# Attention phase: the tensor engine's schedule of ring units changes from a popped queue to a table of places, and constants are tidied

A Trainium2 kernel in raw Bass, reviewed for correctness before it was run.

## The reference

~~~python
import numpy as np
import jax
import jax.numpy as jnp
def _softmax(x, axis=-1):
    return jax.nn.softmax(x, axis=axis)
def _gelu(x):
    return jax.nn.gelu(x, approximate=True)
def _silu(x):
    return jax.nn.silu(x)
def _sigmoid(x):
    return jax.nn.sigmoid(x)
def _layernorm(x, axis=-1, eps=1e-05):
    m = jnp.mean(x, axis=axis, keepdims=True)
    v = jnp.var(x, axis=axis, keepdims=True)
    return (x - m) / jnp.sqrt(v + eps)
def _scatter_add(tgt, idx, src, axis=0):
    return tgt.at[idx].add(src)
def _segment_sum(src, seg, n):
    return jax.ops.segment_sum(src, seg, n)
kernel_name = 'mk_prb_d1_jaxref_r8_88ab10'
def setup_inputs(seed: int=0):
    np.random.seed(seed)
    _w = jnp.asarray
    def _L0_attn_setup():
        import jax, jax.numpy as jnp
        import numpy as np
        N_HEAD = 16
        D_MODEL = 256
        key = jax.random.key(seed)
        ks = jax.random.split(key, 9)
        B, T, C = (2, 256, D_MODEL)
        s = 1.0 / np.sqrt(C)
        return {'idx': jax.random.normal(ks[0], (B, T, C), dtype=jnp.float32), 'Wq': jax.random.normal(ks[1], (C, C), dtype=jnp.float32) * s, 'bq': jnp.zeros((C,), dtype=jnp.float32), 'Wk': jax.random.normal(ks[2], (C, C), dtype=jnp.float32) * s, 'bk': jnp.zeros((C,), dtype=jnp.float32), 'Wv': jax.random.normal(ks[3], (C, C), dtype=jnp.float32) * s, 'bv': jnp.zeros((C,), dtype=jnp.float32), 'Wo': jax.random.normal(ks[4], (C, C), dtype=jnp.float32) * s, 'bo': jnp.zeros((C,), dtype=jnp.float32)}
    _L0_attn_in = _L0_attn_setup()
    def _L0_ffn_setup():
        import jax, jax.numpy as jnp
        import numpy as np
        NUM_EXPERTS = 8
        TOP_K = 2
        HIDDEN = 256
        INTER = 256
        SWIGLU_LIMIT = 7.0
        BATCH, SEQ = (4, 256)
        key = jax.random.key(seed)
        k0, k1, k2, k3, k4 = jax.random.split(key, 5)
        x = jax.random.normal(k0, (BATCH, SEQ, HIDDEN), jnp.float32)
        Wr = jax.random.normal(k1, (HIDDEN, NUM_EXPERTS), jnp.float32) * 0.02
        Wg = jax.random.normal(k2, (NUM_EXPERTS, HIDDEN, INTER), jnp.float32) * 0.02
        Wu = jax.random.normal(k3, (NUM_EXPERTS, HIDDEN, INTER), jnp.float32) * 0.02
        Wd = jax.random.normal(k4, (NUM_EXPERTS, INTER, HIDDEN), jnp.float32) * 0.02
        return {'hidden_states': x, 'Wr': Wr, 'Wg': Wg, 'Wu': Wu, 'Wd': Wd}
    _L0_ffn_in = _L0_ffn_setup()
    _d = {'L0_attn_idx': _L0_attn_in['idx'], 'L0_attn_Wq': _L0_attn_in['Wq'], 'L0_attn_bq': _L0_attn_in['bq'], 'L0_attn_Wk': _L0_attn_in['Wk'], 'L0_attn_bk': _L0_attn_in['bk'], 'L0_attn_Wv': _L0_attn_in['Wv'], 'L0_attn_bv': _L0_attn_in['bv'], 'L0_attn_Wo': _L0_attn_in['Wo'], 'L0_attn_bo': _L0_attn_in['bo'], 'L0_ffn_Wr': _L0_ffn_in['Wr'], 'L0_ffn_Wg': _L0_ffn_in['Wg'], 'L0_ffn_Wu': _L0_ffn_in['Wu'], 'L0_ffn_Wd': _L0_ffn_in['Wd']}
    _x0 = _d['L0_attn_idx']
    _d['L0_attn_idx'] = jax.random.normal(jax.random.fold_in(jax.random.key(seed), 1), (4, 1024, 256), dtype=_x0.dtype)
    del _x0
    return _d
def reference(L0_attn_idx, L0_attn_Wq, L0_attn_bq, L0_attn_Wk, L0_attn_bk, L0_attn_Wv, L0_attn_bv, L0_attn_Wo, L0_attn_bo, L0_ffn_Wr, L0_ffn_Wg, L0_ffn_Wu, L0_ffn_Wd):
    def _L0_attn_ref(idx, Wq, bq, Wk, bk, Wv, bv, Wo, bo):
        import jax, jax.numpy as jnp
        import numpy as np
        N_HEAD = 16
        D_MODEL = 256
        B, T, C = idx.shape
        hs = C // N_HEAD
        def split_heads(x):
            return x.reshape(B, T, N_HEAD, hs).transpose(0, 2, 1, 3)
        q = split_heads(idx @ Wq + bq)
        k = split_heads(idx @ Wk + bk)
        v = split_heads(idx @ Wv + bv)
        scale = 1.0 / jnp.sqrt(jnp.asarray(hs, dtype=idx.dtype))
        scores = jnp.einsum('bhqd,bhkd->bhqk', q, k) * scale
        causal = jnp.tril(jnp.ones((T, T), dtype=bool))
        scores = jnp.where(causal, scores, -jnp.inf)
        attn = jax.nn.softmax(scores, axis=-1)
        out = jnp.einsum('bhqk,bhkd->bhqd', attn, v)
        out = out.transpose(0, 2, 1, 3).reshape(B, T, C)
        return out @ Wo + bo
    def _L0_ffn_ref(hidden_states, Wr, Wg, Wu, Wd):
        import jax, jax.numpy as jnp
        import numpy as np
        NUM_EXPERTS = 8
        TOP_K = 2
        HIDDEN = 256
        INTER = 256
        SWIGLU_LIMIT = 7.0
        BATCH, SEQ = (4, 256)
        router_logits = jnp.einsum('bsh,he->bse', hidden_states, Wr)
        topk_logits, selected = jax.lax.top_k(router_logits, TOP_K)
        router_probs = jax.nn.softmax(topk_logits, axis=-1)
        out = jnp.zeros_like(hidden_states)
        for e in range(NUM_EXPERTS):
            w_e = jnp.where(selected == e, router_probs, 0.0).sum(axis=-1, keepdims=True)
            g = jnp.einsum('bsh,hi->bsi', hidden_states, Wg[e])
            g = jnp.clip(jax.nn.silu(g), -SWIGLU_LIMIT, SWIGLU_LIMIT)
            u = jnp.einsum('bsh,hi->bsi', hidden_states, Wu[e])
            h = jnp.einsum('bsi,ih->bsh', g * u, Wd[e])
            out = out + h * w_e
        return out
    x = L0_attn_idx
    xn = _layernorm(x, axis=-1)
    x = x + _L0_attn_ref(xn, L0_attn_Wq, L0_attn_bq, L0_attn_Wk, L0_attn_bk, L0_attn_Wv, L0_attn_bv, L0_attn_Wo, L0_attn_bo) + _L0_ffn_ref(xn, L0_ffn_Wr, L0_ffn_Wg, L0_ffn_Wu, L0_ffn_Wd)
    return x
_drawn_inputs = setup_inputs
def setup_inputs(seed=0):
    import zlib
    import numpy as np
    out = dict(_drawn_inputs(seed))
    spreads = {'L0_attn_bq': (0.0, 0.72),
     'L0_attn_bk': (0.0, 0.8),
     'L0_attn_bv': (0.0, 0.1),
     'L0_attn_bo': (0.0, 0.1)}
    factors = {'L0_ffn_Wr': 5.54, 'L0_ffn_Wg': 4.828, 'L0_ffn_Wu': 4.769, 'L0_ffn_Wd': 4.777}
    for name, (base, spread) in spreads.items():
        noise = np.random.default_rng([zlib.crc32(name.encode()), seed]).standard_normal(out[name].shape)
        drawn = base * np.exp(spread * noise) if base else spread * noise
        out[name] = jnp.asarray(drawn.astype(out[name].dtype))
    for name, factor in factors.items():
        out[name] = (out[name] * factor).astype(out[name].dtype)
    return out
~~~

## The kernel before

This version passed the check below.

Parts that the change does not touch are left out, as marked.

~~~python
from contextlib import ExitStack
import numpy as np
import concourse.bass as bass
from concourse import mybir
F32 = mybir.dt.float32
F32R = mybir.dt.float32r
BF16 = mybir.dt.bfloat16
U32 = mybir.dt.uint32
ACT = mybir.ActivationFunctionType
ALU = mybir.AluOpType
AX = mybir.AxisListType
P = 128
B, T, C = 4, 1024, 256
H, D = 16, 16
E, I = 8, 256
EPS = 1e-5
LIMIT = 7.0
MASKED = -1e30
KC = C // P
TILES = B * T // P
SUP = 4
SW = SUP * P
NSUP = TILES // SUP
HG = 4
NG = H // HG
GROUPS = B * NG
GC = HG * D
QT = T // P
SCALE = 1.0 / D ** 0.5
VW = 32
Q_PARTS = [0, 0, 0, 1, 1, 2]
K_PARTS = [0, 1, 2, 0, 1, 0]
PR = D * len(Q_PARTS)
SR = PR + 3
STACKS = NG
MOE_UNROLL = 4
MOE_TILES = -(-((2 * B * T + E * (P - 1)) // P) // MOE_UNROLL) * MOE_UNROLL
ZERO_TILES = 8
def wait(engine, semaphore, value):
    if isinstance(value, int) and value <= 0:
        return
    engine.wait_ge(semaphore, value)
def wait_alone(engine, semaphore, value, passed):
    if isinstance(value, int) and value <= 0:
        return
    engine.wait_ge(semaphore, value)
    engine.sem_inc(passed, 1)
def semaphores(nc, stack, names):
    return [stack.enter_context(nc.semaphore(n)) for n in names.split()]
def setup_phase(nc, m, a):
    with ExitStack() as stack:
        w_raw = stack.enter_context(nc.sbuf_tensor("w_raw", [P, KC, 4 * C + E], F32))
        loaded, built, hi_ready, lo_ready = semaphores(
            nc, stack, "weights_loaded constants_built weights_hi weights_lo")
        block = stack.enter_context(nc.Block())
        rows = lambda w: w.rearrange("(k p) c -> p k c", p=P)
        @block.sync
        def _(sp):
            for w, at in ((a["Wq"], 0), (a["Wk"], C), (a["Wv"], 2 * C), (a["Wr"], 3 * C), (a["Wo"], 3 * C + E)):
                sp.dma_start(w_raw[:, :, at:at + w.shape[1]], rows(w)).then_inc(loaded, 16)
            for n, v in enumerate((a["bq"], a["bk"])):
                sp.dma_start(m["qk_bias"][:, n, :], v.rearrange("(k p) -> p k", p=P),
                             allow_slow_non_contiguous=True).then_inc(loaded, 16)
            for n, v in enumerate((a["bv"], a["bo"])):
                sp.dma_start(m["row_bias"][:, n, :], v.rearrange("(o c) -> o c", o=1).broadcast_to([P, C])).then_inc(loaded, 16)
        @block.scalar
# ... lines 67 to 91 left out
def project_phase(nc, m, x, xn_dram, parts_dram, slots_dram):
    with ExitStack() as stack:
        sb = lambda name, shape, dt=F32: stack.enter_context(nc.sbuf_tensor(name, shape, dt))
        ps = lambda name, shape: stack.enter_context(nc.psum_tensor(name, shape, F32))
# ... lines 96 to 115 left out
        PARTS_STORED = 16 * 3 * len(units)
# ... lines 117 to 144 left out
        def _(act):
# ... lines 146 to 149 left out
            def body(it, last):
                for par in range(2):
                    n = 2 * it + par
                    if not last:
                        root(n + 2, par)
                    if not (last and par):
                        hi(n + 1, 1 - par)
                    for u, (q, k) in enumerate(units):
                        act.wait_ge(qk_in_psum, 4 * n + u + 1)
                        wait(act, stored[par], PARTS_STORED * it)
# ... lines 160 to 166 left out
        def _(dve):
# ... lines 168 to 191 left out
            def body(it, last):
                for par in range(2):
                    n = 2 * it + par
                    if not last:
                        moments(n + 2, par, it + 1)
                    if not (last and par):
                        lo(n + 1, 1 - par)
                    if not last:
                        normalise(n + 2, par, it + 1)
                    for u, (q, k) in enumerate(units):
                        dve.wait_ge(part0_ready, 4 * n + u + 1)
                        wait(dve, part2_ready, 4 * (n - 1))
# ... lines 204 to 221 left out
        def _(pool):
# ... lines 223 to 227 left out
            def body(it, last):
                for par in range(2):
                    n = 2 * it + par
                    wait(pool, stored[par], PARTS_STORED * it)
                    for u, (q, k) in enumerate(units):
                        wait_alone(pool, rest_ready, 4 * n + u + 1, m["passed"])
                        nc.gpsimd.tensor_copy(part[:, par, 1, q, k], rest[:, par, q, k]).then_inc(part1_ready, 1)
# ... lines 235 to 240 left out
        def _(pe):
# ... lines 242 to 251 left out
            def body(it, last):
                for par in range(2):
                    n = 2 * it + par
                    if not (last and par):
                        transposes(n + 1, 1 - par)
                    pe.wait_ge(lo_ready, n + 1)
                    for u, (q, k) in enumerate(units):
                        wait(pe, rest_ready, 4 * n + u - 3)
                        terms = [(w, v, c) for c in range(KC) for w, v in passes(par)]
                        for i, (w, v, c) in enumerate(terms):
                            last_mm = nc.tensor.matmul(ps_qk[:, q, k], w[:, c, q * C + k * P:q * C + (k + 1) * P],
                                                       v[:, par, c], start=(i == 0), stop=(i == len(terms) - 1))
                        last_mm.then_inc(qk_in_psum, 1)
                    for j in range(SUP):
                        wait(pe, v_ready, SUP * n + j - 1)
                        for i, (w, v, c) in enumerate(terms):
                            last_mm = nc.tensor.matmul(ps_v[:, j % 2, :C + E], v[:, par, c, j * P:(j + 1) * P],
                                                       w[:, c, 2 * C:3 * C + E], start=(i == 0), stop=(i == len(terms) - 1))
                        last_mm.then_inc(v_in_psum, 1)
            transposes(0, 0)
            rounds(pe, body)
def route_phase(nc, m):
    with ExitStack() as stack:
        sb = lambda name, shape, dt=F32: stack.enter_context(nc.sbuf_tensor(name, shape, dt))
        ps = lambda name, shape: stack.enter_context(nc.psum_tensor(name, shape, F32))
# ... lines 277 to 310 left out
        def _(dve):
# ... lines 312 to 318 left out
            def best(scores, top, mark):
                link(nc.vector.tensor_reduce(top[:], scores, AX.X, ALU.max))
                link(tt(t0[:], scores, per_tile(top[:]), ALU.is_equal))
                link(tt(t0[:], t0[:], order[:], ALU.mult))
                link(nc.vector.tensor_reduce(pick[:], t0[:], AX.X, ALU.max))
                link(tt(mark[:], t0[:], per_tile(pick[:]), ALU.is_equal))
            dve.wait_ge(built, 4)
# ... lines 326 to 329 left out
            tt(chosen[:], first[:], second[:], ALU.add).then_inc(chosen_ready, 1)
            tt(gap[:], top2[:], top1[:], ALU.subtract).then_inc(gap_ready, 1)
            dve.wait_ge(exp_ready, 1)
            link(ts(total[:], gap[:], 1.0, None, ALU.add))
            link(nc.vector.reciprocal(m["weight"][:, 0], total[:]))
            link(tt(m["weight"][:, 1], gap[:], m["weight"][:, 0], ALU.mult))
            dve.wait_ge(counted, 1)
            link(nc.vector.tensor_copy(scan[:, 0], ps_count[:]))
            at, shift = 0, 1
            while shift < TILES:
                nc.vector.tensor_copy(scan[:, 1 - at, :shift], scan[:, at, :shift])
                link(tt(scan[:, 1 - at, shift:], scan[:, at, shift:], scan[:, at, :TILES - shift], ALU.add))
                at, shift = 1 - at, 2 * shift
            incl = scan[:, at]
            link(ts(need[:], incl[:, TILES - 1], 1.0 / P, (P - 1.0) / P - 0.498, ALU.mult, ALU.add))
            link(nc.vector.tensor_copy(need_int[:], need[:]))
            link(nc.vector.tensor_copy(need[:], need_int[:]))
            link(nc.vector.memset(start[:, 0], 0.0))
            link(nc.vector.tensor_copy(start[:, 0, 1:], need[:, :E - 1]))
            for n, shift in enumerate((1, 2, 4)):
                nc.vector.tensor_copy(start[:, n + 1, :shift], start[:, n, :shift])
                link(tt(start[:, n + 1, shift:], start[:, n, shift:], start[:, n, :E - shift], ALU.add))
            link(tt(t0[:], incl, ps_count[:], ALU.subtract))
            link(tt(t0[:], t0[:], ps_rank[:], ALU.add))
            link(ts(need[:], start[:, 3], float(P), None, ALU.mult))
            link(tt(t0[:], t0[:], per_expert(need[:], TILES), ALU.add))
            for n, mark in enumerate((first, second)):
                link(tt(left[:], t0[:], mark[:], ALU.mult))
                link(nc.vector.tensor_reduce(total[:], left[:], AX.X, ALU.add))
                link(nc.vector.tensor_copy(m["slot"][:, n], total[:]))
            link(tt(number[:], per_expert(start[:, 3], MOE_TILES), number[:], ALU.is_le))
            link(nc.vector.tensor_reduce(owner[:], number[:, :, 1:], AX.X, ALU.add))
            link(nc.vector.tensor_copy(m["owner"][:], owner[:]))
STEPS = [(half, i) for half in range(2) for i in range(4 * (half + 1))]
DIAGONAL = [s for s, (half, i) in enumerate(STEPS) if i >= 4 * half]
LAG = 2
P_SETS = 3
S_BANKS = 3
MAX_UNITS = [(j, h, n) for j in range(QT) for n in (4 if j < 2 else 2 if j < 4 else 1,) for h in range(0, HG, n)]
AHEAD = 3
RING = ([("max", 1, u) for u in range(AHEAD, 14)] + [("rows", 0, 0)]
        + [("max", 1, u) for u in range(14, len(MAX_UNITS))] + [("turn", 1, 0)]
        + [("max", 2, u) for u in range(AHEAD)] + [("rows", 0, 1)])
FIRST_RING = [("max", 0, u) for u in range(len(MAX_UNITS))] + [("turn", 0, 0)] + [("max", 1, u) for u in range(AHEAD)]
RING_AT = {7: RING.index(("rows", 0, 0))}
LAST_RING = [r for r in RING if r[0] == "rows"]
def attention_phase(nc, m, parts_dram, xn_dram, slots_dram):
    with ExitStack() as stack:
        sb = lambda name, shape, dt=F32: stack.enter_context(nc.sbuf_tensor(name, shape, dt))
        ps = lambda name, shape: stack.enter_context(nc.psum_tensor(name, shape, F32))
        prob, heads_out = sb("prob", [P, P_SETS, HG, SW]), sb("heads_out", [P, 2, SW])
        neg_max, max_part = sb("neg_max", [P, 2, HG, QT]), sb("max_part", [HG * QT, 2, 3, P], BF16)
        max_rest, recip = sb("max_rest", [HG * QT, 2, P]), sb("recip", [P, 2, 4, HG])
        ps_ring, ps_s, ps_o = ps("ps_ring", [P, 2, 1024]), ps("ps_s", [P, S_BANKS, SW]), ps("ps_o", [P, SW])
        (scores_done, exp_done, masked, values_done, ring_done, ring_free, split, split_ready, copied, recip_ready,
         v_ready, ones_ready) = semaphores(nc, stack, "scores_done exp_done masked values_done ring_done ring_free "
                               "split split_ready heads_copied recip_ready v_ext_ready ones_ready")
        loaded = semaphores(nc, stack, "stack_loaded_even stack_loaded_odd")
        max_loaded = semaphores(nc, stack, "max_loaded_even max_loaded_odd")
        rows, row_slot = sb("rows", [P, 2, 2, C]), sb("row_slot", [P, 2, 2, 2], U32)
        rows_loaded = semaphores(nc, stack, "rows_loaded_even rows_loaded_odd")
        scattered = semaphores(nc, stack, "scattered_even scattered_odd")
        slot_copied, rows_free = semaphores(nc, stack, "slot_copied rows_free")
        rows_view = xn_dram.rearrange("(n j p) c -> p n j c", p=P, j=2)
        block = stack.enter_context(nc.Block())
        q_stack, k_stack, v_ext, attn = m["q_stack"], m["k_stack"], m["v_ext"], m["attn"]
        view = parts_dram.rearrange("r a b (g h d) t -> a r (b g) d h t", g=NG, d=D)
        LOADS = 16 * 2 * len(Q_PARTS)
        NS = len(STEPS)
        def rounds(engine, body):
            with engine.Fori(0, B - 1) as it:
                for g in range(NG):
                    body(NG * it + g, it, g, False)
            for g in range(NG):
                body(NG * (B - 1) + g, B - 1, g, True)
        def group_pairs(it, g):
            return NG // 2 * it + g // 2
        def ring_units(it, g, last):
            before = len(FIRST_RING) + len(RING) * (NG * it + g)
            units = RING
            if last:
                units = [r for r in RING if g + r[1] < NG]
                before -= sum(q + r[1] >= NG for q in range(g) for r in RING)
            start = (len(FIRST_RING) + len(RING) * g - (sum(q + r[1] >= NG for q in range(g) for r in RING) if last else 0)) % 2
            return [(r, before + v, (start + v) % 2) for v, r in enumerate(units)]
        def score_bank(s, h):
            return (HG * s + h) % S_BANKS
        def width(s):
            half, i = STEPS[s]
            first = max(SW * half, P * i)
            return first, SW * (half + 1) - first
        @block.sync
        def _(sp):
            def load(n, g, buf):
                for which, (stk, parts) in enumerate(((q_stack, Q_PARTS), (k_stack, K_PARTS))):
                    for r, part in enumerate(parts):
                        sp.dma_start(stk[D * r:D * (r + 1), buf], view[which, part, n]).then_inc(loaded[g % 2], 16)
            def max_rows(k2, g):
# ... lines 428 to 431 left out
            def load_rows(n, it, g):
                wait_alone(sp, rows_free, n + 1, m["passed"])
                sp.dma_start(rows[:, g % 2:g % 2 + 1], rows_view[:, bass.ds(n, 1)]).then_inc(rows_loaded[g % 2], 16)
            for n in range(2):
                load(n, n, n)
            load_rows(0, 0, 0)
            max_rows(1, 0)
            def body(n, it, g, last):
                if not (last and g + 2 >= NG):
                    sp.wait_ge(scores_done, len(STEPS) * HG * n + 1)
                    load(n + 2, g, (g + 2) % STACKS)
                if not (last and g + 1 >= NG):
                    load_rows(n + 1, it, g + 1)
                    max_rows(n + 2, g + 1)
            rounds(sp, body)
        @block.gpsimd
        def _(pool):
            def values(n, g):
                nc.gpsimd.tensor_copy(v_ext[:, g % 2, :, :, :D],
                                      m["v_all"][:, n].rearrange("p k (h d) -> p k h d", h=HG)).then_inc(v_ready, 1)
            values(0, 0)
            pool.sem_inc(rows_free, 2)
            def scatter(n, it, g):
                nc.gpsimd.tensor_copy(row_slot[:, g % 2], m["slot"][:, :, bass.ds(2 * n, 2)]).then_inc(slot_copied, 1)
                pool.wait_ge(slot_copied, n + 1)
                wait_alone(pool, rows_loaded[g % 2], 16 * (group_pairs(it, g) + 1), m["passed"])
                for j in range(2):
                    for which in range(2):
                        nc.gpsimd.indirect_dma_start(
                            slots_dram, bass.IndirectOffsetOnAxis(ap=row_slot[:, g % 2, which, j:j + 1], axis=0),
                            rows[:, g % 2, j], None).then_inc(scattered[g % 2], 16)
            def body(n, it, g, last):
                for d, s in enumerate(DIAGONAL):
                    wait_alone(pool, exp_done, S_BANKS + HG * (NS * n + s + 1), m["passed"])
                    block_ = prob[:, s % P_SETS, :, :P]
                    nc.gpsimd.affine_select(out=block_, in_=block_, compare_op=ALU.is_ge, fill=0.0, base=0,
                                            pattern=[[0, HG], [1, P]], channel_multiplier=-1).then_inc(masked, 1)
                    if d == 1 and not (last and g + 1 >= NG):
                        pool.wait_ge(values_done, P_SETS + NS * n)
                        values(n + 1, g + 1)
                    if d == 2:
                        scatter(n, it, g)
                wait_alone(pool, scattered[g % 2], 64 * (group_pairs(it, g) + 1), m["passed"])
                pool.sem_inc(rows_free, 1)
            rounds(pool, body)
        @block.scalar
        def _(act):
            act.sem_inc(exp_done, S_BANKS)
            act.sem_inc(copied, 1)
            def copy_out(n, g, half, at):
                act.wait_ge(values_done, P_SETS + NS * n + (4, NS)[half])
                act.wait_ge(ring_done, at - len(RING))
                nc.scalar.activation(heads_out[:, half], ps_o[:], ACT.Copy).then_inc(copied, 1)
            def body(n, it, g, last):
                for s in range(NS):
                    for h in range(HG):
                        _, w = width(s)
                        U = HG * (NS * n + s) + h
                        act.wait_ge(scores_done, U + 1)
                        if h == 0:
                            act.wait_ge(values_done, NS * n + s + 1)
                        nc.scalar.activation(prob[:, s % P_SETS, h, :w], ps_s[:, score_bank(s, h), :w], ACT.Exp,
                                             scale=SCALE).then_inc(exp_done, 1)
                        if (s, h) == (6, 0):
                            copy_out(n, g, 0, len(FIRST_RING) + len(RING) * n)
                copy_out(n, g, 1, len(FIRST_RING) + len(RING) * n)
            rounds(act, body)
        @block.vector
        def _(dve):
            nc.vector.memset(k_stack[PR:P], 1.0).then_inc(ones_ready, 1)
            def ring(unit, n, it, g, at, slot):
                kind, ahead, u = unit
                dve.wait_ge(ring_done, at + 1)
                gg = g + ahead
                if kind == "max":
                    j, h, heads = MAX_UNITS[u]
                    w = (j + 1) * P
                    stride = 1024 // heads if j else P
                    if heads == 2:
                        stride = 512
                    src = ps_ring[:, slot, :heads * stride].rearrange("p (h w) -> p h w", h=heads)[:, :, :w]
                    nc.vector.tensor_reduce(neg_max[:, gg % 2, h:h + heads, j], src, AX.X, ALU.max,
                                            negate=True).then_inc(ring_free, 1)
                elif kind == "turn":
                    src = ps_ring[:HG * QT, slot, :P]
                    mp, rest = max_part[:, gg % 2], max_rest[:, 0]
                    MP = 4 * (n + ahead)
                    nc.vector.tensor_copy(mp[:, 0], src).then_inc(split, 1)
                    dve.wait_ge(split, MP + 1)
                    nc.vector.tensor_tensor(rest, src, mp[:, 0], ALU.subtract).then_inc(split, 1)
                    dve.wait_ge(split, MP + 2)
                    nc.vector.tensor_copy(mp[:, 1], rest).then_inc(split, 1)
                    dve.wait_ge(split, MP + 3)
                    nc.vector.tensor_tensor(mp[:, 2], rest, mp[:, 1], ALU.subtract).then_inc(split, 1)
                    dve.wait_ge(split, MP + 4)
                    dve.sem_inc(split_ready, 1)
                    dve.sem_inc(ring_free, 1)
                else:
                    src = ps_ring[:, slot, :SW].rearrange("p (j h v) -> p j h v", j=4, h=HG)
                    rc = recip[:, u]
                    nc.vector.reciprocal(rc, src[:, :, :, D]).then_inc(recip_ready, 1)
                    dve.wait_ge(recip_ready, 2 * n + u + 1)
                    dst = attn[:, g, bass.ds(QT * it + 4 * u, 4)].rearrange("p j (h d) -> p j h d", h=HG)
                    nc.vector.tensor_tensor(dst, src[:, :, :, :D], rc.rearrange("p j (h o) -> p j h o", o=1).broadcast_to([P, 4, HG, D]),
                                            ALU.mult).then_inc(ring_free, 1)
            for v, r in enumerate(FIRST_RING):
                ring(r, 0, 0, 0, v, v % 2)
            def body(n, it, g, last):
                for r, at, slot in ring_units(it, g, last):
                    ring(r, n, it, g, at, slot)
            rounds(dve, body)
        @block.tensor
        def _(pe):
            def ring(unit, n, it, g, at, slot):
                kind, ahead, u = unit
                gg = g + ahead
                if kind == "turn":
                    wait(pe, ring_free, at)
                    nc.tensor.transpose(ps_ring[:HG * QT, slot, :P], neg_max[:, gg % 2].rearrange("p h j -> p (h j)"),
                                        m["ident"][:]).then_inc(ring_done, 1)
                    return
                wait(pe, ring_free, at - 1)
                if kind == "rows":
                    pe.wait_ge(copied, 2 * n + u + 2)
                    for j in range(4):
                        last = nc.tensor.transpose(ps_ring[:, slot, P * j:P * (j + 1)],
                                                   heads_out[:, u, P * j:P * (j + 1)], m["ident"][:])
                    last.then_inc(ring_done, 1)
                    return
                j, h0, heads = MAX_UNITS[u]
                if u == 0:
                    pe.wait_ge(loaded[gg % 2], LOADS * (group_pairs(it, gg) + 1))
                buf = gg % STACKS
                stride = P if heads == 4 and j == 0 else 256 if heads == 4 else 512
                for hh in range(heads):
                    q = q_stack[:PR, buf, h0 + hh, P * j:P * (j + 1)]
                    w = (j + 1) * P
                    for c in range(0, w, SW):
                        cw = min(SW, w - c)
                        at_ = hh * stride + c
                        diagonal = c + cw == w
                        nc.tensor.matmul(ps_ring[:, slot, at_:at_ + cw], q, k_stack[:PR, buf, h0 + hh, c:c + cw],
                                         start=True, stop=not diagonal)
                    at_ = hh * stride + w - P
                    last = nc.tensor.matmul(ps_ring[:, slot, at_:at_ + P], m["ident_b"][:], m["mask_b"][:],
                                            start=False, stop=True)
                last.then_inc(ring_done, 1)
            for v, r in enumerate(FIRST_RING):
                ring(r, 0, 0, 0, v, v % 2)
            pe.wait_ge(ones_ready, 1)
            pe.sem_inc(values_done, P_SETS)
            def scores(n, it, g, s, h):
                half, i = STEPS[s]
                first, w = width(s)
                U = HG * (NS * n + s) + h
                if s == 0 and h == 0:
                    pe.wait_ge(max_loaded[g % 2], 48 * (group_pairs(it, g) + 1))
                pe.wait_ge(exp_done, U + 1)
                nc.tensor.matmul(ps_s[:, score_bank(s, h), :w], k_stack[:SR, g % STACKS, h, P * i:P * (i + 1)],
                                 q_stack[:SR, g % STACKS, h, first:first + w], start=True, stop=True).then_inc(scores_done, 1)
            def sums(n, g, s):
                half, i = STEPS[s]
                first, w = width(s)
                pe.wait_ge(exp_done, S_BANKS + HG * (NS * n + s + 1))
                if s in DIAGONAL:
                    pe.wait_ge(masked, len(DIAGONAL) * n + DIAGONAL.index(s) + 1)
                if i == 0:
                    pe.wait_ge(copied, 2 * n + half + 1)
                if s == 0:
                    pe.wait_ge(v_ready, n + 1)
                for h in range(HG):
                    last = nc.tensor.matmul(ps_o[VW * h:VW * (h + 1), first - SW * half:first - SW * half + w],
                                            v_ext[:, g % 2, i, h], prob[:, s % P_SETS, h, :w],
                                            start=(i == 0), stop=(s in (3, NS - 1)))
                last.then_inc(values_done, 1)
            def body(n, it, g, last):
                queue = ring_units(it, g, last)
                def one(n_units=1):
                    for _ in range(n_units):
                        if queue:
                            r, at, slot = queue.pop(0)
                            ring(r, n, it, g, at, slot)
                for s in range(NS + LAG):
                    if s < NS:
                        for h in range(HG):
                            scores(n, it, g, s, h)
                            if h % 2 and queue and (queue[0][0] != ("rows", 0, 0) or s >= 7) and queue[0][0] not in (("turn", 1, 0), ("max", 2, 0), ("rows", 0, 1)):
                                one()
                    if s == NS - 1 and queue and queue[0][0][0] == "turn":
                        one()
                    if s >= LAG:
                        sums(n, g, s - LAG)
                while queue:
                    one()
            rounds(pe, body)
def expert_phase(nc, m, a, slots_dram, y_dram):
    with ExitStack() as stack:
        sb = lambda name, shape, dt=F32: stack.enter_context(nc.sbuf_tensor(name, shape, dt))
        ps = lambda name, shape: stack.enter_context(nc.psum_tensor(name, shape, F32))
        W = 2 * I + C
        w_hi, w_lo, w_raw = sb("we_hi", [P, E, KC, W], F32R), sb("we_lo", [P, E, KC, W], F32R), sb("we_raw", [P, 2, KC, W])
        x_in, y_out = sb("slot_in", [P, MOE_UNROLL, C]), sb("slot_out", [P, MOE_UNROLL, C])
        xt_hi, xt_lo, ht_hi, ht_lo = (sb(n, [P, 2, KC, P], F32R) for n in ("sx_hi", "sx_lo", "sh_hi", "sh_lo"))
        gate, clipped, inner = (sb(n, [P, 2, I]) for n in ("gate", "clipped", "inner"))
        ps_xt, ps_gu, ps_ht, ps_y = (ps(n, [P, 2, 512]) for n in ("ps_sx", "ps_gu", "ps_sh", "ps_y"))
        (w_hi_ready, w_lo_ready, x_turned, x_hi, x_lo, gu_done, gate_ready, clip_ready, inner_ready, h_turned,
         h_hi, h_lo, y_done, y_copied) = semaphores(
            nc, stack, "we_hi_ready we_lo_ready x_turned x_hi x_lo gu_done gate_ready clip_ready inner_ready "
            "h_turned h_hi h_lo y_done y_copied")
        w_loaded = semaphores(nc, stack, "we_loaded_even we_loaded_odd")
        x_loaded = semaphores(nc, stack, " ".join(f"slot_loaded_{r}" for r in range(MOE_UNROLL)))
        y_stored = semaphores(nc, stack, " ".join(f"slot_stored_{r}" for r in range(MOE_UNROLL)))
        block = stack.enter_context(nc.Block())
        x_view = slots_dram.rearrange("(k p) c -> p k c", p=P)
        y_view = y_dram.rearrange("(k p) c -> p k c", p=P)
        ROUNDS = MOE_TILES // MOE_UNROLL
        TURN, GU, HT, DOWN = 1, 2, 3, 4
        def rounds(engine, body):
            body(0, lambda k: 0 <= k)
            body(1, lambda k: 0 <= k)
            with engine.Fori(2, ROUNDS) as it:
                body(it, lambda k: True)
            body(ROUNDS, lambda k: k < MOE_TILES)
        def tiles(it, valid):
            for r in range(MOE_UNROLL):
                k = MOE_UNROLL * it + r
                ok = (lambda back, k=k: valid(k - back) if isinstance(k, int) else True)
                yield k, r, ok
        @block.sync
        def _(sp):
            for e in range(E):
                wait(sp, w_lo_ready, e - 1)
                for w, at in ((a["Wg"], 0), (a["Wu"], I), (a["Wd"], 2 * I)):
                    sp.dma_start(w_raw[:, e % 2, :, at:at + I], w[e].rearrange("(c p) i -> p c i", p=P)).then_inc(w_loaded[e % 2], 16)
            def body(it, valid):
                for k, r, ok in tiles(it, valid):
                    if ok(0):
# ... lines 669 to 708 left out
        def _(pool):
            def body(it, valid):
                for k, r, ok in tiles(it, valid):
                    if ok(GU):
                        j, q = k - GU, (r - GU) % 2
                        pool.wait_ge(gate_ready, j + 1)
                        wait_alone(pool, inner_ready, j - 1, m["passed"])
                        nc.gpsimd.tensor_scalar(clipped[:, q], gate[:, q], LIMIT, -LIMIT, ALU.min, ALU.max).then_inc(clip_ready, 1)
            rounds(pool, body)
        @block.vector
# ... lines 719 to 741 left out
        def _(pe):
            pe.wait_ge(w_lo_ready, E)
            def body(it, valid):
                for k, r, ok in tiles(it, valid):
# ... lines 746 to 752 left out
                    if ok(GU):
# ... lines 754 to 757 left out
                        terms = [(w, v, c) for c in range(KC) for w, v in ((w_hi, xt_hi), (w_hi, xt_lo), (w_lo, xt_hi))]
                        for i, (w, v, c) in enumerate(terms):
                            last = nc.tensor.matmul(ps_gu[:, q], v[:, q, c], w[:, e, c, :2 * I], start=(i == 0), stop=(i == len(terms) - 1))
                        last.then_inc(gu_done, 1)
                    if ok(HT):
# ... lines 763 to 768 left out
                    if ok(DOWN):
# ... lines 770 to 773 left out
                        terms = [(w, v, c) for c in range(KC) for w, v in ((w_hi, ht_hi), (w_hi, ht_lo), (w_lo, ht_hi))]
                        for i, (w, v, c) in enumerate(terms):
                            last = nc.tensor.matmul(ps_y[:, q, :C], v[:, q, c], w[:, e, c, 2 * I:], start=(i == 0), stop=(i == len(terms) - 1))
                        last.then_inc(y_done, 1)
            rounds(pe, body)
def output_phase(nc, m, x, y_dram, out):
    with ExitStack() as stack:
        sb = lambda name, shape, dt=F32: stack.enter_context(nc.sbuf_tensor(name, shape, dt))
        ps = lambda name, shape: stack.enter_context(nc.psum_tensor(name, shape, F32))
# ... lines 783 to 797 left out
        WO = 3 * C + E
# ... lines 799 to 803 left out
        def _(sp):
            def body(it):
                for r in range(2):
                    t = 2 * it + r
                    wait(sp, biased_ready, t - 1)
                    sp.dma_start(x_in[:, r:r + 1], x_view[:, bass.ds(t, 1)]).then_inc(x_loaded[r], 16)
                    if not isinstance(t, int) or t:
                        store(t - 1, 1 - r)
            def store(t, r):
# ... lines 813 to 819 left out
        def _(pool):
            def body(it):
                for r in range(2):
                    t = 2 * it + r
                    wait(pool, result_ready, t - 1)
                    nc.gpsimd.tensor_copy(y_slot[:, r], m["slot"][:, :, bass.ds(t, 1)]).then_inc(slot_ready, 1)
                    wait_alone(pool, slot_ready, t + 1, m["passed"])
                    for which in range(2):
# ... lines 828 to 869 left out
        def _(pe):
            def body(it):
                for r in range(2):
# ... lines 873 to 880 left out
                    terms = [(w, v, c) for c in range(KC) for w, v in ((m["w_hi"], a_hi), (m["w_hi"], a_lo), (m["w_lo"], a_hi))]
                    for i, (w, v, c) in enumerate(terms):
                        last = nc.tensor.matmul(ps_z[:, r, :C], v[:, r, c], w[:, c, WO:WO + C], start=(i == 0), stop=(i == len(terms) - 1))
                    last.then_inc(projected, 1)
            rounds(pe, body)
def program(nc, a, out):
    xn_dram = nc.dram_tensor("xn_scratch", (B * T, C), F32, kind="Internal").ap()
    parts_dram = nc.dram_tensor("parts_scratch", (3, 2, B, C, T), BF16, kind="Internal").ap()
    slots_dram = nc.dram_tensor("slots_scratch", (MOE_TILES * P, C), F32, kind="Internal").ap()
    y_dram = nc.dram_tensor("y_scratch", (MOE_TILES * P, C), F32, kind="Internal").ap()
    with ExitStack() as stack:
        shapes = {
# ... lines 893 to 895 left out
            "attn": ([P, NG, TILES, GC], F32), "logits": ([P, TILES, E], F32),
            "weight": ([P, 2, TILES], F32), "slot": ([P, 2, TILES], U32), "owner": ([P, MOE_TILES], U32),
        }
        m = {n: stack.enter_context(nc.sbuf_tensor(n, sh, dt)) for n, (sh, dt) in shapes.items()}
        m["passed"] = stack.enter_context(nc.semaphore("passed"))
        with ExitStack() as stack2:
            more = {"v_all": ([P, GROUPS, QT, GC], F32), "v_ext": ([P, 2, QT, HG, VW], F32)}
            m.update({n: stack2.enter_context(nc.sbuf_tensor(n, sh, dt)) for n, (sh, dt) in more.items()})
            setup_phase(nc, m, a)
            project_phase(nc, m, a["x"], xn_dram, parts_dram, slots_dram)
            route_phase(nc, m)
            with ExitStack() as stack3:
                more = {"q_stack": ([P, STACKS, HG, T], BF16), "k_stack": ([P, STACKS, HG, T], BF16)}
                m.update({n: stack3.enter_context(nc.sbuf_tensor(n, sh, dt)) for n, (sh, dt) in more.items()})
                attention_phase(nc, m, parts_dram, xn_dram, slots_dram)
        expert_phase(nc, m, a, slots_dram, y_dram)
        output_phase(nc, m, a["x"], y_dram, out)
NAMES = {"x": "L0_attn_idx", "Wq": "L0_attn_Wq", "bq": "L0_attn_bq", "Wk": "L0_attn_Wk", "bk": "L0_attn_bk",
         "Wv": "L0_attn_Wv", "bv": "L0_attn_bv", "Wo": "L0_attn_Wo", "bo": "L0_attn_bo", "Wr": "L0_ffn_Wr",
         "Wg": "L0_ffn_Wg", "Wu": "L0_ffn_Wu", "Wd": "L0_ffn_Wd"}
def kernel(**inputs):
# ... lines 917 to 920 left out
    for short, name in NAMES.items():
        v = np.ascontiguousarray(inputs[name])
        arrays[f"in_{short}"] = v
        a[short] = nc.dram_tensor(f"in_{short}", v.shape, mybir.dt.from_np(v.dtype), kind="ExternalInput").ap()
    out = nc.dram_tensor("out", (B, T, C), F32, kind="ExternalOutput").ap()
# ... lines 926 to 928 left out
~~~

## The change

The tensor engine interleaves ring units (maximum scores for the next head group, transposes of finished outputs, the turn of the maxima) with the score matmuls. The change replaces the queue and its chain of conditions with a table, `RING_PLACE`, that gives each unit the step and head it follows, or "end". The order of units in `RING` stays as it was, so the vector engine and the slot parity need no change. Two unused constants go, and a local in the vector engine's turn gets a clearer name.

~~~diff
--- before.py
+++ after.py
@@ -369,11 +369,13 @@
 AHEAD = 3
 RING = ([("max", 1, u) for u in range(AHEAD, 14)] + [("rows", 0, 0)]
         + [("max", 1, u) for u in range(14, len(MAX_UNITS))] + [("turn", 1, 0)]
         + [("max", 2, u) for u in range(AHEAD)] + [("rows", 0, 1)])
+RING_PLACE = {r: "end" for r in RING}
+RING_PLACE.update({r: (v // 2, 2 * (v % 2) + 1) for v, r in enumerate(r for r in RING if r[:2] == ("max", 1))})
+RING_PLACE["rows", 0, 0] = RING_PLACE["max", 1, 14 - 1]
+RING_PLACE["turn", 1, 0] = (len(STEPS) - 1, HG - 1)
 FIRST_RING = [("max", 0, u) for u in range(len(MAX_UNITS))] + [("turn", 0, 0)] + [("max", 1, u) for u in range(AHEAD)]
-RING_AT = {7: RING.index(("rows", 0, 0))}
-LAST_RING = [r for r in RING if r[0] == "rows"]
 def attention_phase(nc, m, parts_dram, xn_dram, slots_dram):
     with ExitStack() as stack:
         sb = lambda name, shape, dt=F32: stack.enter_context(nc.sbuf_tensor(name, shape, dt))
         ps = lambda name, shape: stack.enter_context(nc.psum_tensor(name, shape, F32))
@@ -514,17 +516,17 @@
                                             negate=True).then_inc(ring_free, 1)
                 elif kind == "turn":
                     src = ps_ring[:HG * QT, slot, :P]
                     mp, rest = max_part[:, gg % 2], max_rest[:, 0]
-                    MP = 4 * (n + ahead)
+                    before = 4 * (n + ahead)
                     nc.vector.tensor_copy(mp[:, 0], src).then_inc(split, 1)
-                    dve.wait_ge(split, MP + 1)
+                    dve.wait_ge(split, before + 1)
                     nc.vector.tensor_tensor(rest, src, mp[:, 0], ALU.subtract).then_inc(split, 1)
-                    dve.wait_ge(split, MP + 2)
+                    dve.wait_ge(split, before + 2)
                     nc.vector.tensor_copy(mp[:, 1], rest).then_inc(split, 1)
-                    dve.wait_ge(split, MP + 3)
+                    dve.wait_ge(split, before + 3)
                     nc.vector.tensor_tensor(mp[:, 2], rest, mp[:, 1], ALU.subtract).then_inc(split, 1)
-                    dve.wait_ge(split, MP + 4)
+                    dve.wait_ge(split, before + 4)
                     dve.sem_inc(split_ready, 1)
                     dve.sem_inc(ring_free, 1)
                 else:
                     src = ps_ring[:, slot, :SW].rearrange("p (j h v) -> p j h v", j=4, h=HG)
@@ -604,26 +606,22 @@
                                             v_ext[:, g % 2, i, h], prob[:, s % P_SETS, h, :w],
                                             start=(i == 0), stop=(s in (3, NS - 1)))
                 last.then_inc(values_done, 1)
             def body(n, it, g, last):
-                queue = ring_units(it, g, last)
-                def one(n_units=1):
-                    for _ in range(n_units):
-                        if queue:
-                            r, at, slot = queue.pop(0)
-                            ring(r, n, it, g, at, slot)
+                places = {}
+                for r, at, slot in ring_units(it, g, last):
+                    places.setdefault(RING_PLACE[r], []).append((r, at, slot))
+                def ring_behind(place):
+                    for r, at, slot in places.get(place, []):
+                        ring(r, n, it, g, at, slot)
                 for s in range(NS + LAG):
                     if s < NS:
                         for h in range(HG):
                             scores(n, it, g, s, h)
-                            if h % 2 and queue and (queue[0][0] != ("rows", 0, 0) or s >= 7) and queue[0][0] not in (("turn", 1, 0), ("max", 2, 0), ("rows", 0, 1)):
-                                one()
-                    if s == NS - 1 and queue and queue[0][0][0] == "turn":
-                        one()
+                            ring_behind((s, h))
                     if s >= LAG:
                         sums(n, g, s - LAG)
-                while queue:
-                    one()
+                ring_behind("end")
             rounds(pe, body)
 def expert_phase(nc, m, a, slots_dram, y_dram):
     with ExitStack() as stack:
         sb = lambda name, shape, dt=F32: stack.enter_context(nc.sbuf_tensor(name, shape, dt))
~~~

## The check

The check is the build for the chip, then a run in the instruction-level simulator with its race detector on. The run must end, and the outputs must be finite and agree with the reference within bounds. The ways it can end:

A. it passes
B. a data race: two accesses to the same memory (SBUF, PSUM or DRAM) that nothing orders, a PSUM bank conflict among them
C. a semaphore race: a wait that different increments can meet, or an increment or clear that is not ordered with a wait and can change what the wait sees
D. deadlock or hang: instructions wait on each other for ever, whether the build finds the cycle, the simulator stops, or the run times out
E. NaN or inf turns up in an output or on the way
F. wrong values: finite, but they differ from the reference by more than the check allows
G. a read of memory that was never written or still holds another tile's data, or an access out of bounds
H. the build refuses the kernel: no space, an operand or instruction that the hardware rules do not allow, or a check of the builder such as low-precision accumulation
I. the chip stops the program with an error

## The review, before the run

**Order of units and ring slots.** `RING` has 25 entries: 11 "max" units (u = 3..13), rows 0, 8 "max" units (u = 14..21), the turn, three "max 2" units and rows 1. The vector engine still walks `ring_units` in that order. On the tensor engine the table gives max unit v the place `(v // 2, 2 * (v % 2) + 1)`, for v = 0..18, so (0,1), (0,3) and so on up to (9,1). Rows 0 shares the place of u = 13 and is appended behind it. The turn is at (11, 3), and the rest run at "end". Issue order therefore equals `RING` order, and `at`, `slot`, `ring_free` and `ring_done` still agree. Safe.

**Where rows 0 now stands.** This is the place to trust least. Unit u = 13 is v = 10, so its place is (5, 1), and rows 0 is issued there too. The old code held it back with `queue[0][0] != ("rows", 0, 0) or s >= 7`, so it ran at (7, 1).

Rows 0 begins with `pe.wait_ge(copied, 2 * n + u + 2)`, which for n = 0 is `copied >= 2`. Only `act.sem_inc(copied, 1)` at the start and `copy_out` raise `copied`. It therefore stands at 1 until the half-0 `copy_out` has run.

The scalar engine calls that copy at `if (s, h) == (6, 0)`, after the exponential of (6, 0). Two things must come first, and both stand behind rows 0 in the tensor engine's program:

- The exponential of (6, 0) needs `scores_done >= U + 1` with U = 24, so 25. At (5, 1) the tensor engine has issued U = 0..21, so `scores_done` reaches 22.
- `copy_out` needs `values_done >= P_SETS + NS * n + 4`, which is 7. At step 5 `sums(n, g, s - LAG)` is `sums(3)`, and it comes after the head loop. When the tensor engine stands at (5, 1), sums 0, 1 and 2 are done, so `values_done` is 3 + 3 = 6.

The tensor engine thus waits for a copy that waits for the tensor engine's own later instructions. Each queue is in order, so nothing lets (5, 2), `sums(3)` or (6, 0) past the wait.

**The other engines at that point.**
- The scalar engine finishes the exponential of (5, 1) and waits for `scores_done` 23.
- The vector engine waits for `ring_done` 38, which is rows 0 at `at` = 26 + 11 = 37.
- GpSimd passes the diagonal steps 0..3 and stops at step 8, which needs `exp_done` 39.
- Sync can finish only work that is already enabled.

No engine increments `copied`. This happens in the first group of the first trip, before any output is produced. The earliest sound place would be in step 6 behind `scores(6, 0)`, since by then `sums(3)` has been issued.

**Other waits up to the stall.** `scores` waits `exp_done >= U + 1` with three credits, as before. The exponential of (5, 0) waits `values_done >= 6` and gets exactly 6. The max units at (0,1) to (5,1) keep their old positions. Nothing earlier in the run has changed, so no race or bad read is newly possible before the stall.

**Turn.** The old code issued it after the head loop of step 11. Place (11, 3) is behind the last `scores` of that step, before `sums(9)`, so the position is the same.

**End units and last trip.** `ring_units` filters by `g + r[1] < NG`, and `places.get(place, [])` tolerates missing entries. For g = 3 of the last trip only the two rows units remain, and rows 0 again sits at (5, 1).

**Python and removed names.** Tuple keys and the generator inside `enumerate` are valid. `RING_AT` and `LAST_RING` are not used in the code shown. `before` replaces `MP` with the same value.

**Memory, shapes, numerics.** No tile, bank, access pattern or dtype changes. The PSUM layout of `ps_ring`, `ps_s` and `ps_o` is as in the version that passed.

Chances: A 2%, B 1%, C 0.5%, D 95%, E 0.2%, F 0.5%, G 0.3%, H 0.4%, I 0.1%.

Forecast: D

## The result

The version deadlocked.

~~~text
DeadlockException: Deadlock detected!
simulate(): machine quiescent with 15 timeline(s) still parked — deadlock:
  core 0 I-10257: parked on DeviceAcquire { device: Engine { engine: DVE, component: WAIT_STAGE }, role: OTHER, parts: DeviceParts { mask: 65535, mode: 0 } }
  core 0 I-1789: parked on SemWait { wait: SyncWait { sync_type: semaphore, id: 142, ant_name: Some("split_ready"), wait_mode: sem_ge_reg, wait_value: None, wait_reg: Some("SP_tmp_1741") }, receive_overhead_ns: 0 }
  core 0 I-2091: parked on SemWait { wait: SyncWait { sync_type: semaphore, id: 136, ant_name: Some("exp_done"), wait_mode: sem_ge_reg, wait_value: None, wait_reg: Some("Pool_tmp_2088") }, receive_overhead_ns: 8 }
  core 0 I-2772: parked on SemWait { wait: SyncWait { sync_type: semaphore, id: 135, ant_name: Some("scores_done"), wait_mode: sem_ge_reg, wait_value: None, wait_reg: Some("Activation_tmp_2769") }, receive_overhead_ns: 8 }
  core 0 I-2774: parked on DeviceAcquire { device: Engine { engine: Activation, component: WAIT_STAGE }, role: OTHER, parts: DeviceParts { mask: 65535, mode: 0 } }
  core 0 I-4297: parked on SemWait { wait: SyncWait { sync_type: semaphore, id: 139, ant_name: Some("ring_done"), wait_mode: sem_ge_reg, wait_value: None, wait_reg: Some("DVE_tmp_4294") }, receive_overhead_ns: 7 }
  core 0 I-5393: parked on DeviceAcquire { device: Engine { engine: PE, component: WAIT_STAGE }, role: OTHER, parts: DeviceParts { mask: 65535, mode: 0 } }
  core 0 I-5393: parked on SemWait { wait: SyncWait { sync_type: semaphore, id: 143, ant_name: Some("heads_copied"), wait_mode: sem_ge_reg, wait_value: None, wait_reg: Some("PE_tmp_5390") }, receive_overhead_ns: 29 }
  core 0 I-5394: parked on DeviceAcquire { device: Engine { engine: PE, component: WAIT_STAGE }, role: OTHER, parts: DeviceParts { mask: 65535, mode: 0 } }
  core 0 I-5395: parked on DeviceAcquire { device: Engine { engine: PE, component: WAIT_STAGE }, role: OTHER, parts: DeviceParts { mask: 65535, mode: 0 } }
  core 0 I-5396: parked on DeviceAcquire { device: Engine { engine: PE, component: WAIT_STAGE }, role: OTHER, parts: DeviceParts { mask: 65535, mode: 0 } }
  core 0 I-5398: parked on DeviceAcquire { device: Engine { engine: PE, component: WAIT_STAGE }, role: OTHER, parts: DeviceParts { mask: 65535, mode: 0 } }
  Core 0: PE waits for ACT, ACT waits for PE.
  The program has branches, so an instruction said to be still to come may never run.
[cut]
~~~

## The repair

A later version passed the same check. Against the failing version:

~~~diff
--- before.py
+++ after.py
@@ -364,21 +364,24 @@
 DIAGONAL = [s for s, (half, i) in enumerate(STEPS) if i >= 4 * half]
 LAG = 2
 P_SETS = 3
 S_BANKS = 3
 MAX_UNITS = [(j, h, n) for j in range(QT) for n in (4 if j < 2 else 2 if j < 4 else 1,) for h in range(0, HG, n)]
 AHEAD = 3
 RING = ([("max", 1, u) for u in range(AHEAD, 14)] + [("rows", 0, 0)]
         + [("max", 1, u) for u in range(14, len(MAX_UNITS))] + [("turn", 1, 0)]
         + [("max", 2, u) for u in range(AHEAD)] + [("rows", 0, 1)])
+BEFORE_ROWS = RING.index(("rows", 0, 0))
+ROWS_PLACE = 14
 RING_PLACE = {r: "end" for r in RING}
-RING_PLACE.update({r: (v // 2, 2 * (v % 2) + 1) for v, r in enumerate(r for r in RING if r[:2] == ("max", 1))})
-RING_PLACE["rows", 0, 0] = RING_PLACE["max", 1, 14 - 1]
+for v, r in enumerate(RING[:RING.index(("turn", 1, 0))]):
+    v += ROWS_PLACE - BEFORE_ROWS if v >= BEFORE_ROWS else 0
+    RING_PLACE[r] = (v // 2, 2 * (v % 2) + 1)
 RING_PLACE["turn", 1, 0] = (len(STEPS) - 1, HG - 1)
 FIRST_RING = [("max", 0, u) for u in range(len(MAX_UNITS))] + [("turn", 0, 0)] + [("max", 1, u) for u in range(AHEAD)]
 def attention_phase(nc, m, parts_dram, xn_dram, slots_dram):
     with ExitStack() as stack:
         sb = lambda name, shape, dt=F32: stack.enter_context(nc.sbuf_tensor(name, shape, dt))
         ps = lambda name, shape: stack.enter_context(nc.psum_tensor(name, shape, F32))
         prob, heads_out = sb("prob", [P, P_SETS, HG, SW]), sb("heads_out", [P, 2, SW])
         neg_max, max_part = sb("neg_max", [P, 2, HG, QT]), sb("max_part", [HG * QT, 2, 3, P], BF16)
         max_rest, recip = sb("max_rest", [HG * QT, 2, P]), sb("recip", [P, 2, 4, HG])
~~~

## Why

**The fault.** These lines give rows 0 its place on the tensor engine:

`RING_PLACE.update({r: (v // 2, 2 * (v % 2) + 1) for v, r in enumerate(r for r in RING if r[:2] == ("max", 1))})`

`RING_PLACE["rows", 0, 0] = RING_PLACE["max", 1, 14 - 1]`

Unit u = 13 is v = 10, so its place is (5, 1), and rows 0 follows it there. The removed queue carried the condition `queue[0][0] != ("rows", 0, 0) or s >= 7`, which kept rows 0 until (7, 1). The table kept the order of `RING` but dropped that delay.

**Code order, first group (n = 0).**
- Tensor engine: scores (5, 1), max unit 13, rows 0, scores (5, 2), scores (5, 3), max unit 14, `sums(3)`, scores (6, 0).
- Scalar engine: exp (5, 1), exp (5, 2), exp (5, 3), exp (6, 0), then `copy_out` of half 0.

Rows 0 waits at `pe.wait_ge(copied, 2 * n + u + 2)`, that is for 2. `act.sem_inc(copied, 1)` left the count at 1, and only `copy_out` raises it again.

At (5, 1) the tensor engine has issued U = 0..21, so `scores_done` ends at 22. Exp (5, 2) needs 23, and that increment comes from scores (5, 2), which stands behind rows 0. Further along, `copy_out` needs `values_done` 7. The count is 6 until `sums(3)`, which is also behind rows 0.

**The tool's message.** It shows the PE on `heads_copied` and the Activation engine on `scores_done`, with "PE waits for ACT, ACT waits for PE." The rest are followers. The vector engine waits on `ring_done` for rows 0, by count 38. GpSimd waits on `exp_done`, by count 39 for step 8. Sync waits on `split_ready`, which the unissued turn would raise. The other PE entries are queued for the engine's wait stage.

**The repair.** The loop over `RING[:RING.index(("turn", 1, 0))]` removes the fault. `BEFORE_ROWS` is 11 and `ROWS_PLACE` is 14, so every index from 11 on moves up by 3. Rows 0 gets 14, which is (7, 1). Unit 14 gets (7, 3), and unit 21 gets (11, 1), ahead of the turn at (11, 3). By count, these are the places the old queue gave.

This is a cure. Scores (7, 1) is U = 29 and waits for `exp_done` 30: three initial credits and 27 exponentials, up to (6, 2). On the scalar engine exp (6, 2) stands behind `copy_out`, so the copy is done before rows 0 waits for it. No wait was weakened.

The renaming of `MP` to `before` and the removal of `RING_AT` and `LAST_RING` have nothing to do with the fault. The repair leaves both as they are.

**Not settled.** The waits hold register values, so the numbers 2, 23, 38 and 39 come from the code, not from the tool. The sync engine's `max_rows` is left out above. A place in step 6 behind scores (6, 0) should also avoid the cycle, by count, but was not run.

## On a chip

The chip would hang as well: the tensor engine would wait for a copy that depends on its own later matmuls, and the run would time out. The Trainium skill's TensorE page says matmuls stay in program order and only weight loads are pulled ahead, and its page on debugging hangs lists unsatisfiable semaphore waits among the usual causes. This was not run on a chip.

## The review in hindsight

The review was right on the letter, the place and the cycle. What decided it was not stopping at "Issue order therefore equals `RING` order". It compared the new place (5, 1) with the old hold `s >= 7`, then followed `copied` back to `copy_out` and found both of that copy's needs behind rows 0 in the tensor engine's program. The tool's pair, `heads_copied` against `scores_done`, is the one it derived, and its vector and GpSimd waits match the semaphores named.

One omission, harmless to the forecast: it says the units at (0,1) to (5,1) keep their places, but not that units 14 to 21 moved too. In the old queue they stood behind the held rows 0 and ran from (7, 3) on. The new table put them from (5, 3) on. The repair puts these back as well. Its line on the sync engine is also vague, where the tool shows a wait on `split_ready`.

## What to carry to other kernels

When a queue with conditions becomes a fixed table, check each item's new place as well as the order, since a condition such as `s >= 7` may be what keeps a wait behind the work that satisfies it. For every moved wait, name the engine that raises the semaphore, list what that engine must first receive, and confirm that every part of it that the waiter itself supplies, directly or through another engine, stands earlier in the waiter's own program. Count this for the first trip with the initial credits included: here one group was enough to stall.
